# A change to a kernel

A Trainium2 kernel in Tile for eight cores. Each change is traced through the code before it is run; then its result is given, and at the end why.

## The inputs

From the reference program:

~~~python
kernel_name = 'mk_conv_seq_d2_conv_nchw512_3912d8'
~~~

The reference program's inputs, by name, type and shape, before any split over the cores:

~~~text
x: bfloat16 [8, 512, 32, 32]
L0_conv_Wq: bfloat16 [512, 512]
L0_conv_bq: bfloat16 [512]
L0_conv_Wk: bfloat16 [512, 512]
L0_conv_bk: bfloat16 [512]
L0_conv_Wv: bfloat16 [512, 512]
L0_conv_bv: bfloat16 [512]
L0_conv_Wo: bfloat16 [512, 512]
L0_conv_bo: bfloat16 [512]
L0_conv_Wsp: bfloat16 [8, 512]
L0_conv_bsp: bfloat16 [8]
L0_conv_Wse1: bfloat16 [32, 512]
L0_conv_bse1: bfloat16 [32]
L0_conv_Wse2: bfloat16 [512, 32]
L0_conv_bse2: bfloat16 [512]
L0_conv_gamma: bfloat16 [512]
L0_conv_beta: bfloat16 [512]
L1_conv_PE: bfloat16 [32, 32, 32]
L1_conv_Wq: bfloat16 [256, 512]
L1_conv_bq: bfloat16 [256]
L1_conv_Wk: bfloat16 [256, 512]
L1_conv_bk: bfloat16 [256]
L1_conv_Wv: bfloat16 [512, 512]
L1_conv_bv: bfloat16 [512]
L1_conv_W1: bfloat16 [512, 512]
L1_conv_b1: bfloat16 [512]
L1_conv_W2: bfloat16 [512, 512]
L1_conv_b2: bfloat16 [512]
~~~

## The kernel

This version passes the check below.

~~~python
import math
from contextlib import ExitStack
import ml_dtypes
import numpy as np
from concourse import mybir
from concourse.libnrt import PhysicalAddress, get_dma_mask_from_physical, logical_to_physical_core_id
BF = mybir.dt.bfloat16
F32 = mybir.dt.float32
AF = mybir.ActivationFunctionType
OP = mybir.AluOpType
AX = mybir.AxisListType
NT = 8
CT = 4
H = 8
def input_shard_spec():
    return {"x": (("core_a", "core_b", "hbm"), None, None, None)}
def _pool_tables():
    n = np.arange(1024)
    r, c = n // 32, n % 32
    pm = np.zeros((1024, 49), np.float32)
    up = np.zeros((49, 1024), np.float32)
    for i in range(7):
        r0, r1 = math.floor(i * 32 / 7), math.ceil((i + 1) * 32 / 7)
        for j in range(7):
            c0, c1 = math.floor(j * 32 / 7), math.ceil((j + 1) * 32 / 7)
            pm[(r >= r0) & (r < r1) & (c >= c0) & (c < c1), i * 7 + j] = 1.0
    cell = (r * 7 // 32) * 7 + (c * 7 // 32)
    up[cell, n] = 1.0
    return pm, up
SCALE0 = 0.125
SCALE1 = 1.0 / math.sqrt(32.0)
def send_piece(tc, cc, sem, dst_ap, src_ap, first, stores):
    for arm in tc.SwitchCoreId([mybir.EngineType.Pool, mybir.EngineType.SP], n=256):
        rank = arm.logical % 8
        if rank == 0:
            if first:
                cc.wait_entry_barrier(synchronizes=[dst_ap(None)])
            inc = 0
            for r in range(1, 8):
                src = logical_to_physical_core_id(arm.logical + r, arm.node_id_4, trn_type="TRN2")
                inc += bin(get_dma_mask_from_physical(src, arm.pa.phys)).count("1")
            cc.wait_inc(sem, inc, acquire=[dst_ap(None)])
            stores()
        else:
            dst = logical_to_physical_core_id(arm.logical - rank, arm.node_id_4, trn_type="TRN2")
            pa = PhysicalAddress.from_phys(dst, node_id=arm.node_id_4)
            cc.remote_dma(dst_ap(rank), src_ap, remote_sem=sem, pid=pa.pnc, routing_id=pa.rid,
                          dma_engine_mask=get_dma_mask_from_physical(arm.pa.phys, dst))
def kernel(tc, ins, outs):
    nc = tc.nc
    out = outs[0]
    pm_np, up_np = _pool_tables()
    pm_d = nc.inline_tensor(np.ascontiguousarray(pm_np.reshape(8, 128, 49).transpose(1, 0, 2)), name="pm_tab")
    up_d = nc.inline_tensor(up_np.astype(ml_dtypes.bfloat16), name="up_tab")
    id_d = nc.inline_tensor(np.eye(128).astype(ml_dtypes.bfloat16), name="id_tab")
    hm_np = np.zeros((128, 2), np.float32)
    for i in range(2):
        hm_np[(np.arange(128) % 64) // 32 == i, i] = 1.0
    hmask_d = nc.inline_tensor(hm_np, name="hmask_tab")
    def mm(*a, **k):
        return tc.keep_in_program_order(nc.tensor.matmul(*a, **k))
    def trn(*a):
        return tc.keep_in_program_order(nc.tensor.transpose(*a))
    with ExitStack() as es:
        cp = es.enter_context(tc.sbuf_pool(name="const", bufs=1))
        ep = es.enter_context(tc.sbuf_pool(name="epool", bufs=14))
        sp = es.enter_context(tc.sbuf_pool(name="small", bufs=2))
        ps_av = es.enter_context(tc.psum_pool(name="ps_av", bufs=1))
        ps0 = ExitStack()
        ps_s = ps0.enter_context(tc.psum_pool(name="ps_s0", bufs=2))
        ps_pj = ps0.enter_context(tc.psum_pool(name="ps_pj", bufs=2))
        def slot(dt=F32):
            return ps_s.tile([128, 2, 512] if dt == F32 else [128, 4, 512], dt, tag="s", name="s")
        def bank(dt=F32):
            if ps_pj is None:
                return slot(dt)
            return ps_pj.tile([128, 1, 512] if dt == F32 else [128, 2, 512], dt, tag="pj", name="pj")
        xs = cp.tile([128, CT, 1024], BF, name="xs", tag="tx")
        xin = ins["x"].rearrange("b (t p) h w -> p (b t) (h w)", p=128)
        for t in range(CT):
            (nc.sync if t % 2 == 0 else nc.scalar).dma_start(out=xs[:, t, :], in_=xin[:, t, :])
        wse1 = cp.tile([32, 512], BF, name="wse1")
        nc.sync.dma_start(out=wse1[:], in_=ins["L0_conv_Wse1"][:, :])
        ident = cp.tile([128, 128], BF, name="ident")
        nc.scalar.dma_start(out=ident[:], in_=id_d[:, :])
        wse2 = cp.tile([128, CT, 32], BF, name="wse2")
        nc.scalar.dma_start(out=wse2[:], in_=ins["L0_conv_Wse2"].rearrange("(t p) j -> p t j", p=128))
        wT = {}
        for nm in ["L0_conv_Wq", "L0_conv_Wk", "L0_conv_Wv", "L0_conv_Wo", "L1_conv_Wq", "L1_conv_Wk",
                   "L1_conv_Wv", "L1_conv_W1", "L1_conv_W2"]:
            ro = ins[nm].shape[0]
            w = cp.tile([128, CT, ro], BF, name="wT_" + nm, tag="tw_" + nm)
            nc.sync.dma_start_transpose(out=w[:, :, :], in_=ins[nm][:, :])
            wT[nm] = w
        col = {}
        vcols = {}
        def load_vecs(tag, vecs):
            n = sum(k for _, k in vecs)
            vrow = cp.tile([n, 128], BF, name="vrow" + tag)
            o = 0
            for name, k in vecs:
                if k == 2:
                    for c in range(2):
                        for d in range(2):
                            nc.gpsimd.dma_start(out=vrow[o:o + 2, d * 64 + c * 32:d * 64 + c * 32 + 32],
                                                in_=ins[name].rearrange("(k c d e) -> c d k e", k=2, c=2, d=2)[c, d])
                else:
                    nc.gpsimd.dma_start(out=vrow[o:o + k, :], in_=ins[name].rearrange("(k p) -> k p", p=128))
                col[name] = (tag, o)
                o += k
            return vrow
        def turn_vecs(tag, vrow):
            n = vrow.shape[0]
            p = bank(BF)
            trn(p[:, 0, 0:n], vrow[:, :], ident[0:n, 0:n])
            vcols[tag] = cp.tile([128, n], F32, name="vcol" + tag)
            nc.vector.tensor_copy(vcols[tag][:], p[:, 0, 0:n])
        def vc(name, t, k=1):
            tag, o = col[name]
            return vcols[tag][:, o + t:o + t + k]
        vrow_a = load_vecs("a", [("L0_conv_bse2", 4), ("L0_conv_bq", 4), ("L0_conv_bk", 4)])
        bse1 = cp.tile([32, 1], BF, name="bse1")
        nc.gpsimd.dma_start(out=bse1[:], in_=ins["L0_conv_bse1"].rearrange("(p f) -> p f", f=1))
        wsp = cp.tile([8, 512], BF, name="wsp")
        nc.gpsimd.dma_start(out=wsp[:], in_=ins["L0_conv_Wsp"][:, :])
        rows = cp.tile([1, 512 * 2 + 8], BF, name="rows")
        nc.gpsimd.dma_start(out=rows[:, 1024:1032], in_=ins["L0_conv_bsp"].rearrange("(o f) -> o f", o=1))
        pm = cp.tile([128, NT, 49], F32, name="pm", tag="toT")
        nc.gpsimd.dma_start(out=pm[:], in_=pm_d[:, :, :])
        up = cp.tile([49, 1024], BF, name="up")
        nc.gpsimd.dma_start(out=up[:], in_=up_d[:, :])
        vrow_b = load_vecs("b", [("L0_conv_bv", 4), ("L0_conv_gamma", 4), ("L0_conv_beta", 4), ("L1_conv_b1", 4),
                                 ("L1_conv_b2", 4), ("L1_conv_bq", 2), ("L1_conv_bk", 2)])
        for i, nm in enumerate(["L0_conv_bo", "L1_conv_bv"]):
            nc.gpsimd.dma_start(out=rows[:, 512 * i:512 * (i + 1)], in_=ins[nm].rearrange("(o f) -> o f", o=1))
        hmask = cp.tile([128, 2], F32, name="hmask")
        nc.gpsimd.dma_start(out=hmask[:], in_=hmask_d[:, :])
        k1 = cp.tile([128, 2, 1024], BF, name="k1")
        for t in range(2):
            for j in range(4):
                nc.gpsimd.dma_start(out=k1[32 * j:32 * j + 32, t, :], in_=ins["L1_conv_PE"].rearrange("d h w -> d (h w)"))
        ones = cp.tile([1, 128], BF, name="ones")
        nc.vector.memset(ones[:], 1.0)
        e8 = cp.tile([1, 128], BF, name="e8")
        nc.vector.memset(e8[:], 0.0)
        nc.vector.memset(e8[:, 8:9], 1.0)
        xpow = cp.tile([128, 1], F32, name="xpow")
        nc.vector.memset(xpow[:], -0.5)
        mrow = cp.tile([128, 1024], BF, name="mrow")
        mv = cp.tile([128, CT, 128], BF, name="mv")
        psum_x = cp.tile([128, CT], F32, name="psum_x")
        xf = cp.tile([128, CT, 1024], BF, name="xf", tag="txf")
        for t in range(CT):
            nc.vector.tensor_scalar(xf[:, t, :], xs[:, t, :], 1.0, 0.0, OP.mult, OP.add, accum_out=psum_x[:, t:t + 1])
        w_ps = slot(BF)
        for t in range(CT):
            trn(w_ps[:, 0, t * 32:(t + 1) * 32], wse1[:, t * 128:(t + 1) * 128], ident[0:32, 0:32])
        for t in range(CT):
            trn(w_ps[0:32, 2, t * 128:(t + 1) * 128], wse2[:, t, :], ident[:, :])
        wse1T = cp.tile([128, CT, 32], BF, name="wse1T")
        nc.scalar.copy(wse1T[:], w_ps[:, 0, 0:128].rearrange("p (t k) -> p t k", t=CT))
        wse2T = cp.tile([32, 512], BF, name="wse2T")
        nc.scalar.copy(wse2T[:], w_ps[0:32, 2, :])
        turn_vecs("a", vrow_a)
        w3_ps = slot(BF)
        for t in range(CT):
            trn(w3_ps[:, 0, t * 8:t * 8 + 8], wsp[:, t * 128:(t + 1) * 128], ident[0:8, 0:8])
        wspT = cp.tile([128, CT, 8], BF, name="wspT")
        nc.scalar.copy(wspT[:], w3_ps[:, 0, 0:32].rearrange("p (t k) -> p t k", t=CT))
        pooled = cp.tile([128, CT], BF, name="pooled")
        nc.vector.tensor_scalar(pooled[:], psum_x[:], 1.0 / 1024, None, OP.mult)
        h_ps = slot()
        for t in range(CT):
            mm(h_ps[0:32, 0, 0:1], wse1T[:, t, :], pooled[:, t:t + 1], start=t == 0, stop=t == CT - 1)
        h1 = cp.tile([32, 1], BF, name="h1")
        nc.vector.tensor_scalar(h1[:], h_ps[0:32, 0, 0:1], bse1[:], 0.0, OP.add, OP.max)
        for t in range(CT):
            mm(h_ps[:, 1, t:t + 1], wse2T[:, t * 128:(t + 1) * 128], h1[:], start=True, stop=True)
        cw = cp.tile([128, CT], F32, name="cw")
        nc.vector.tensor_tensor(cw[:], h_ps[:, 1, 0:CT], vc("L0_conv_bse2", 0, 4), OP.add)
        nc.scalar.activation(cw[:], cw[:], AF.Tanh, scale=0.5)
        nc.vector.tensor_scalar(cw[:], cw[:], 0.5, 0.5, OP.mult, OP.add)
        for t in (0, 3, 1, 2):
            if t == 3:
                nc.scalar.activation(xf[:, t, :], xs[:, t, :], AF.Copy, scale=cw[:, t:t + 1])
            else:
                nc.vector.tensor_scalar(xf[:, t, :], xs[:, t, :], cw[:, t:t + 1], None, OP.mult)
        sp_ps = slot()
        for n in range(NT):
            for t in range(CT):
                mm(sp_ps[:, 0, n * 8:n * 8 + 8], xs[:, t, n * 128:(n + 1) * 128], wspT[:, t, :],
                   start=(n == 0 and t == 0), stop=False, skip_group_check=True)
        for n in range(NT):
            mm(sp_ps[:, 0, n * 8:n * 8 + 8], ones[:, 0:128], rows[:, 1024:1032], start=False, stop=True, skip_group_check=True)
        th = cp.tile([128, 64], F32, name="th")
        nc.scalar.activation(th[:], sp_ps[:, 0, 0:64], AF.Tanh, scale=0.5)
        mgb = cp.tile([49, 8], BF, name="mgb")
        mtok = cp.tile([128, NT, H], F32, name="mtok")
        minv = cp.tile([128, NT, H], F32, name="minv")
        def mask_cells():
            p = bank()
            for n in range(NT):
                mm(p[0:49, 0, 0:8], pm[:, n, :], th[:, n * 8:n * 8 + 8], start=n == 0, stop=n == NT - 1)
            nc.vector.tensor_scalar(mgb[:], p[0:49, 0, 0:8], 0.0, None, OP.is_gt)
        def mask_tokens():
            p = bank()
            for n in range(NT):
                mm(p[:, 0, n * 8:n * 8 + 8], up[:, n * 128:(n + 1) * 128], mgb[:], start=True, stop=True)
            nc.vector.tensor_copy(mtok[:], p[:, 0, 0:64].rearrange("p (n h) -> p n h", n=NT))
            nc.vector.tensor_copy(v0[:, :, :, 64:65], mtok[:].unsqueeze(3))
            nc.vector.tensor_scalar(minv[:], mtok[:], -1.0, 1.0, OP.mult, OP.add)
        def mask_rows():
            nc.vector.memset(mrow[:], 1.0)
            for c in range(2):
                p = bank()
                mm(p[0:8, 0, :], mgb[:], up[:, c * 512:(c + 1) * 512], start=True, stop=True)
                nc.vector.tensor_scalar(mrow[0:8, c * 512:(c + 1) * 512], p[0:8, 0, :], -1.0, 1.0, OP.mult, OP.add)
        qk0 = cp.tile([128, 2, CT, 1024], BF, name="qk0", tag="tqk0")
        q0, k0 = qk0[:, 0], qk0[:, 1]
        v01 = cp.tile([128, NT * H * 65 + NT * 512], BF, name="v01", tag="tv01")
        v0 = v01[:, 0:NT * H * 65].rearrange("p (m h d) -> p m h d", m=NT, h=H)
        v1 = v01[:, NT * H * 65:].rearrange("p (m c) -> p m c", m=NT)
        est = cp.tile([128, 16, 2, 512], BF, name="est", tag="tbig")
        X1 = cp.tile([128, CT, 1024], BF, name="X1")
        qz = cp.tile([128, 2, 2, 1024], BF, name="qz")
        oT = cp.tile([128, CT, 1024], BF, name="oT", tag="toT")
        u9 = cp.tile([128, 512], BF, name="u9")
        bvb = cp.tile([128, 512], BF, name="bvb")
        wqk1 = {}
        denall = cp.tile([128, 2, CT, 2, 4], F32, name="denall")
        sum0 = cp.tile([128, CT, 4, 2, 2], F32, name="sum0")
        sum1 = cp.tile([128, CT, 4, 2], F32, name="sum1")
        def hsl(a):
            return slice(a * 512, (a + 1) * 512)
        def proj0(p, b, dst, w, bn, t, c, act=False):
            for ct in range(CT):
                mm(p[:, b, :], wT[w][:, ct, t * 128:(t + 1) * 128], xf[:, ct, hsl(c)], start=ct == 0, stop=ct == CT - 1)
            yield
            if act:
                nc.scalar.activation(dst[:, t, hsl(c)], p[:, b, :], AF.Identity, bias=vc(bn, t))
            else:
                nc.vector.tensor_scalar(dst[:, t, hsl(c)], p[:, b, :], vc(bn, t), None, OP.add)
        def q_0(p, b, t, c, act=False):
            return proj0(p, b, q0, "L0_conv_Wq", "L0_conv_bq", t, c, act)
        def k_0(p, b, t, c, act=False):
            return proj0(p, b, k0, "L0_conv_Wk", "L0_conv_bk", t, c, act)
        def v_0(p, b, m):
            for ct in range(CT):
                mm(p[:, b, :], xf[:, ct, m * 128:(m + 1) * 128], wT["L0_conv_Wv"][:, ct, :], start=ct == 0, stop=ct == CT - 1)
            yield
            mb = mtok[:, m, :].unsqueeze(2).to_broadcast([128, H, 64])
            nc.vector.tensor_tensor(v0[:, m, :, 0:64], p[:, b, :].rearrange("p (h d) -> p h d", h=H), mb, OP.mult)
            vdone.add(m)
        vdone = set()
        def mean_rows(p, b):
            xmean = cp.tile([128, CT], BF, name="xmean")
            nc.vector.tensor_tensor(xmean[:], pooled[:], cw[:], OP.mult)
            for t in range(CT):
                for ct in range(CT):
                    mm(p[:, b, t:t + 1], wT["L0_conv_Wv"][:, ct, t * 128:(t + 1) * 128], xmean[:, ct:ct + 1],
                       start=ct == 0, stop=ct == CT - 1)
            yield
            nc.vector.memset(mv[:], 0.0)
            for t in range(CT):
                for j in range(2):
                    nc.vector.tensor_copy(mv[64 * j:64 * j + 64, t, 2 * t + j:2 * t + j + 1], p[64 * j:64 * j + 64, b, t:t + 1])
                nc.vector.tensor_copy(mv[:, t, 8:9], vc("L0_conv_bv", t))
        def u_rows(p, b):
            for ct in range(CT):
                mm(p[:, b, :], mv[:, ct, :], wT["L0_conv_Wo"][:, ct, :], start=ct == 0, stop=False)
            mm(p[:, b, :], e8[:], rows[:, 0:512], start=False, stop=True)
            yield
            nc.vector.tensor_copy(u9[:], p[:, b, :])
        def bv_rows(p, b):
            mm(p[:, b, :], ones[:, 0:128], rows[:, 512:1024], start=True, stop=True)
            yield
            nc.vector.tensor_copy(bvb[:], p[:, b, :])
        def prep_l1():
            for nm in ("L1_conv_Wq", "L1_conv_Wk"):
                w = cp.tile([128, CT, 256], BF, name="wp_" + nm)
                src = wT[nm][:].rearrange("p t (k c d e) -> p t k c d e", k=2, c=2, d=2)
                dst = w[:].rearrange("p t (k d c e) -> p t k d c e", k=2, c=2, d=2)
                for t in range(CT):
                    for k in range(2):
                        for c in range(2):
                            nc.gpsimd.tensor_copy(dst[:, t, k, :, c, :], src[:, t, k, c, :, :])
                wqk1[nm] = w
            for t in range(2):
                for i in range(2):
                    nc.vector.tensor_scalar(qz[:, t, i, :], k1[:, t, :], vc("L1_conv_bq", t), hmask[:, i:i + 1], OP.add, OP.mult)
                nc.vector.tensor_scalar(k1[:, t, :], k1[:, t, :], vc("L1_conv_bk", t), None, OP.add)
        at = {}
        atT = {}
        yn = {}
        def half_tiles(a):
            at[a] = cp.tile([128, 4, 512], BF, name=f"at{a}", tag="tat")
            atT[a] = cp.tile([128, CT, 512], BF, name=f"atT{a}", tag=f"tatT{a}")
            yn[a] = cp.tile([128, 4, 512], BF, name=f"yn{a}", tag="tyn")
        def s_0(u):
            a, t, m = u
            s = slot()
            ms = slice(m * 128, (m + 1) * 128)
            for j in range(2):
                mm(s[:, j, :], k0[64 * j:64 * j + 64, t, ms], q0[64 * j:64 * j + 64, t, hsl(a)], start=True, stop=True)
            e = ep.tile([128, 2, 512], BF, tag="e", name="e")
            nc.scalar.activation(e[:], s[:], AF.Exp, scale=SCALE0)
            return e
        def av_0(a, t, m, e, av):
            for n in range(4):
                for j in range(2):
                    mm(av[:, j, n * 65:n * 65 + 65], e[:, j, n * 128:(n + 1) * 128], v0[:, m, 2 * t + j, :],
                       start=(m == 0 and n == 0), stop=m == NT - 1, skip_group_check=True)
        def fin_0(a, t, av):
            avv = av[:, :, 0:260].rearrange("p b (n d) -> p b n d", n=4)
            den = denall[:, a, t]
            mi = minv[:, 4 * a:4 * a + 4, 2 * t:2 * t + 2].rearrange("p n h -> p h n")
            mk = mtok[:, 4 * a:4 * a + 4, 2 * t:2 * t + 2].rearrange("p n h -> p h n")
            nc.vector.tensor_tensor(den, avv[:, :, :, 64], mi, OP.add)
            r = sp.tile([128, 2, 4], F32, tag="r", name="r")
            nc.vector.reciprocal(r[:], den)
            nc.vector.tensor_tensor(r[:], r[:], mk, OP.mult)
            nc.vector.tensor_tensor(
                at[a][:, :, t * 128:(t + 1) * 128].rearrange("p n (h d) -> p h n d", h=2), avv[:, :, :, 0:64],
                r[:].unsqueeze(3).to_broadcast([128, 2, 4, 64]), OP.mult)
        def tr_at(p, b, a, t):
            for n in range(4):
                trn(p[:, b, n * 128:(n + 1) * 128], at[a][:, n, t * 128:(t + 1) * 128], ident[:])
            yield
            nc.vector.tensor_copy(atT[a][:, t, :], p[:, b, :])
        def wo_ln(p, b, a, n):
            ns = slice((4 * a + n) * 128, (4 * a + n + 1) * 128)
            y = p[:, b, :]
            mm(y, mrow[:, ns], u9[:], start=True, stop=False, skip_group_check=True)
            for ct in range(CT):
                mm(y[:, ct * 128:(ct + 1) * 128], xf[:, ct, ns], ident[:], start=False, stop=False, skip_group_check=True)
            for ct in range(CT):
                mm(y, atT[a][:, ct, n * 128:(n + 1) * 128], wT["L0_conv_Wo"][:, ct, :], start=False, stop=ct == CT - 1, skip_group_check=True)
            yield
            st = sp.tile([128, 6], F32, tag="st", name="st")
            nc.vector.bn_stats(st[:], y)
            mvv = sp.tile([128, 2], F32, tag="mvv", name="mvv")
            nc.vector.bn_aggr(mvv[:], st[:])
            rs = sp.tile([128, 1], F32, tag="rs", name="rs")
            nc.vector.tensor_scalar(rs[:], mvv[:, 1:2], 1e-5, None, OP.add)
            nc.gpsimd.tensor_tensor(rs[:], rs[:], xpow[:], OP.pow)
            nc.vector.tensor_scalar(yn[a][:, n, :], y, mvv[:, 0:1], rs[:], OP.subtract, OP.mult)
        def tr_x1(p, b, a, ct):
            for n in range(4):
                trn(p[:, b, n * 128:(n + 1) * 128], yn[a][:, n, ct * 128:(ct + 1) * 128], ident[:])
            yield
            nc.vector.tensor_scalar(X1[:, ct, hsl(a)], p[:, b, :], vc("L0_conv_gamma", ct), vc("L0_conv_beta", ct), OP.mult, OP.add)
        def proj1(p, b, nm, t, c):
            for ct in range(CT):
                mm(p[:, b, :], wqk1[nm][:, ct, t * 128:(t + 1) * 128], X1[:, ct, hsl(c)], start=ct == 0, stop=ct == CT - 1)
        def q_1(p, b, t, c):
            proj1(p, b, "L1_conv_Wq", t, c)
            yield
            for i in range(2):
                qd = qz[:, t, i, hsl(c)]
                nc.vector.scalar_tensor_tensor(qd, p[:, b, :], hmask[:, i:i + 1], qd, OP.mult, OP.add)
        def k_1(p, b, t, c):
            proj1(p, b, "L1_conv_Wk", t, c)
            yield
            nc.vector.tensor_tensor(k1[:, t, hsl(c)], p[:, b, :], k1[:, t, hsl(c)], OP.add)
        def v_1(p, b, m):
            for ct in range(CT):
                mm(p[:, b, :], X1[:, ct, m * 128:(m + 1) * 128], wT["L1_conv_Wv"][:, ct, :], start=ct == 0, stop=ct == CT - 1)
            yield
            nc.vector.tensor_tensor(v1[:, m, :], p[:, b, :], bvb[:], OP.add)
        def s_1pair(hp, m, c, e):
            t, i = divmod(hp, 2)
            s = slot()
            ms = slice(m * 128, (m + 1) * 128)
            for j in range(2):
                mm(s[:, j, :], k1[64 * j:64 * j + 64, t, ms], qz[64 * j:64 * j + 64, t, i, hsl(c)], start=True, stop=True)
            nc.scalar.activation(e, s[:], AF.Exp, scale=SCALE1)
        def sums(hp, m, e, part):
            for j in range(2):
                jk = sp.tile([128, 512], BF, tag="jk", name="jk", bufs=1)
                nc.vector.tensor_scalar(jk[:], e[:, j, :], 1.0, 0.0, OP.mult, OP.add, accum_out=sum0[:, hp, m, j, part:part + 1])
        def s_1full(hp, m):
            t, i = divmod(hp, 2)
            ms = slice(m * 128, (m + 1) * 128)
            s = [slot(), slot()]
            for c in range(2):
                for j in range(2):
                    mm(s[j][:, c, :], k1[64 * j:64 * j + 64, t, ms], qz[64 * j:64 * j + 64, t, i, hsl(c)], start=True, stop=True)
            es_ = []
            for j in range(2):
                e = ep.tile([128, 2, 512], BF, tag="e", name="e")
                nc.scalar.activation(e[:], s[j][:], AF.Exp, scale=SCALE1, accum_out=sum1[:, hp, m - 4, j:j + 1])
                es_.append(e)
            return es_
        vn = {}
        def vscale0(hp):
            sm = sp.tile([128, 4, 2], F32, tag="sm", name="sm")
            nc.vector.tensor_tensor(sm[:], sum0[:, hp, :, :, 0], sum0[:, hp, :, :, 1], OP.add)
            nc.vector.reciprocal(sm[:], sm[:])
            w = cp.tile([128, 8, 2, 64], BF, tag="tw_L1_conv_W" + "qk"[hp % 2], name="vn")
            nc.vector.tensor_tensor(w[:, 0:4], v1[:, 0:4, hp * 128:(hp + 1) * 128].rearrange("p m (h d) -> p m h d", h=2),
                                    sm[:].unsqueeze(3).to_broadcast([128, 4, 2, 64]), OP.mult)
            vn[hp] = w
        def vscale1(hp, m):
            sm = sp.tile([128, 2], F32, tag="sm1", name="sm1")
            nc.vector.reciprocal(sm[:], sum1[:, hp, m - 4, :])
            nc.vector.tensor_tensor(vn[hp][:, m], v1[:, m, hp * 128:(hp + 1) * 128].rearrange("p (h d) -> p h d", h=2),
                                    sm[:].unsqueeze(2).to_broadcast([128, 2, 64]), OP.mult)
        def av_1(hp, m, ea, eb, av):
            for c in range(2):
                for j, e in enumerate((ea[c], eb[c])):
                    mm(av[64 * j:64 * j + 64, c, :], vn[hp][:, m, j, :], e, start=m == 0, stop=m == NT - 1)
        def fin_1(hp, c, av, act):
            (nc.scalar.copy if act else nc.vector.tensor_copy)(oT[:, hp, hsl(c)], av[:, c, :])
        def chunk(*work, dt=F32):
            if ps_pj is not None and (dt == F32 or len(work) > 2):
                per = 1 if dt == F32 else 2
                for i in range(0, len(work), per):
                    p = bank(dt)
                    parts = [f(p, b, *args) for b, (f, *args) in enumerate(work[i:i + per])]
                    for g in parts:
                        next(g)
                    for g in parts:
                        next(g, None)
                return
            p = bank(dt)
            parts = [f(p, b, *args) for b, (f, *args) in enumerate(work)]
            for g in parts:
                next(g)
            for g in parts:
                next(g, None)
        half_tiles(0)
        L0U = [(a, t, m) for a in range(2) for t in range(CT) for m in range(NT)]
        bg = {
            0: [lambda: chunk((v_0, 0), (v_0, 1))],
            1: [lambda: chunk((k_0, 1, 0), (k_0, 1, 1))],
            2: [lambda: chunk((q_0, 1, 0), (v_0, 2))],
            3: [lambda: chunk((v_0, 3), (v_0, 4))],
            4: [lambda: chunk((v_0, 5), (k_0, 2, 0))],
            5: [lambda: chunk((v_0, 6), (k_0, 2, 1))],
            6: [lambda: chunk((v_0, 7), (q_0, 2, 0))],
            8: [lambda: turn_vecs("b", vrow_b), lambda: chunk((k_0, 3, 0),)],
            9: [lambda: chunk((k_0, 3, 1),), prep_l1],
            10: [lambda: chunk((q_0, 3, 0),)],
            11: [mask_rows, lambda: chunk((mean_rows,),)],
            12: [lambda: chunk((q_0, 0, 1),)],
            13: [lambda: chunk((u_rows,), (bv_rows,))],
            14: [lambda: chunk((q_0, 1, 1),), lambda: chunk((tr_at, 0, 0), (tr_at, 0, 1), dt=BF)],
            16: [lambda: half_tiles(1), lambda: chunk((q_0, 2, 1),)],
            17: [lambda: chunk((tr_at, 0, 2), (tr_at, 0, 3), dt=BF)],
            18: [lambda: chunk((wo_ln, 0, 0), (wo_ln, 0, 1))],
            19: [lambda: chunk((wo_ln, 0, 2), (wo_ln, 0, 3))],
            20: [lambda: chunk((q_0, 3, 1),)],
            21: [lambda: chunk(*[(tr_x1, 0, ct) for ct in range(CT)], dt=BF)],
            23: [lambda: chunk((k_1, 0, 0), (q_1, 0, 0))],
            25: [lambda: chunk((k_1, 1, 0), (q_1, 1, 0))],
            27: [lambda: chunk((v_1, 0), (v_1, 1))],
            28: [lambda: chunk((tr_at, 1, 0), (tr_at, 1, 1), dt=BF)],
            29: [lambda: chunk((v_1, 2), (v_1, 3))],
            33: [lambda: chunk((tr_at, 1, 2), (tr_at, 1, 3), dt=BF)],
            34: [lambda: chunk((wo_ln, 1, 0), (wo_ln, 1, 1))],
            35: [lambda: chunk((wo_ln, 1, 2), (wo_ln, 1, 3))],
            37: [lambda: chunk(*[(tr_x1, 1, ct) for ct in range(CT)], dt=BF)],
            38: [lambda: chunk((q_1, 0, 1), (q_1, 1, 1))],
            39: [lambda: chunk((k_1, 0, 1),)],
            41: [lambda: chunk((v_1, 4), (v_1, 5))],
            43: [lambda: chunk((v_1, 6), (v_1, 7))],
            46: [lambda: chunk((k_1, 1, 1),)],
        }
        def pump(i):
            for f in bg.pop(i, ()):
                f()
        pend = []
        cur = {}
        def do_av0(limit, keep):
            n = 0
            while pend and n < limit and len(pend) > keep and pend[0][2] in vdone:
                a, t, m, e = pend.pop(0)
                if m == 0:
                    if n:
                        pump(ses)
                    cur["av"] = ps_av.tile([128, 2, 512], F32, tag="av", name="av")
                av_0(a, t, m, e, cur["av"])
                if m == NT - 1:
                    fin_0(a, t, cur["av"])
                n += 1
        ses = 0
        chunk((q_0, 0, 0), (k_0, 0, 0, True))
        for s_i in range(32):
            for u in L0U[2 * s_i:2 * s_i + 2]:
                pend.append((*u, s_0(u)))
            if s_i == 0:
                mask_cells()
                chunk((k_0, 0, 1, True),)
                mask_tokens()
            do_av0(3, 2)
            pump(ses)
            ses += 1
        ps0.close()
        ps_s = es.enter_context(tc.psum_pool(name="ps_s1", bufs=3))
        ps_pj = None
        for s_i in range(8):
            for k in range(2):
                hp, m = divmod(2 * s_i + k, 4)
                s_1pair(hp, m, 0, est[:, hp * 4 + m])
            do_av0(2, 0)
            pump(ses)
            if s_i >= 4:
                sums(0, s_i - 4, est[:, s_i - 4], 0)
            ses += 1
        assert not pend
        eb = {}
        for hp in range(CT):
            for s_i in range(2):
                for m in (2 * s_i, 2 * s_i + 1):
                    e = ep.tile([128, 2, 512], BF, tag="e", name="e")
                    s_1pair(hp, m, 1, e[:])
                    eb[hp, m] = e
                    sums(hp, m, e, 1)
                if hp:
                    for m in ((5, 6), (7,))[s_i]:
                        ea, ebb = eb[hp - 1, m]
                        av_1(hp - 1, m, (ea[:, 0, :], ea[:, 1, :]), (ebb[:, 0, :], ebb[:, 1, :]), cur["av"])
                    if s_i == 1:
                        for c in range(2):
                            fin_1(hp - 1, c, cur["av"], False)
                pump(ses)
                ses += 1
            vscale0(hp)
            for m in range(4, 8):
                eb[hp, m] = s_1full(hp, m)
                vscale1(hp, m)
                if hp < CT - 1:
                    sums(hp + 1, m - 4, est[:, hp * 4 + m], 0)
                if m == 4:
                    cur["av"] = ps_av.tile([128, 2, 512], F32, tag="av", name="av")
                for mm_ in ({4: (), 5: (0, 1), 6: (2, 3, 4), 7: (5,)} if hp == CT - 1 else {4: (), 5: (), 6: (0, 1), 7: (2, 3, 4)})[m]:
                    if mm_ < 4:
                        a0, a1 = est[:, hp * 4 + mm_], eb[hp, mm_]
                        av_1(hp, mm_, (a0[:, 0, :], a1[:, 0, :]), (a0[:, 1, :], a1[:, 1, :]), cur["av"])
                    else:
                        ea, ebb = eb[hp, mm_]
                        av_1(hp, mm_, (ea[:, 0, :], ea[:, 1, :]), (ebb[:, 0, :], ebb[:, 1, :]), cur["av"])
                pump(ses)
                ses += 1
        mj = sp.tile([1, 1], F32, tag="mj", name="mj")
        tc.keep_in_program_order(nc.scalar.activation(mj[:], xpow[0:1, :], AF.Mish))
        for m in (6, 7):
            ea, ebb = eb[CT - 1, m]
            av_1(CT - 1, m, (ea[:, 0, :], ea[:, 1, :]), (ebb[:, 0, :], ebb[:, 1, :]), cur["av"])
        assert not bg, bg
        for c in range(2):
            fin_1(CT - 1, c, cur["av"], c == 1)
        hm = cp.tile([128, CT, 1024], BF, name="hm", tag="tx")
        fin = cp.tile([128, 4, CT, 256], BF, name="fin", tag="txf")
        big = cp.tile([128, 2, 7, CT, 256], BF, name="recv01", tag="tbig")
        r2 = cp.tile([128, 7, CT, 256], BF, name="recv2", tag="tqk0")
        r3 = cp.tile([128, 7, CT, 256], BF, name="recv3", tag="tv01")
        recv = [big[:, 0], big[:, 1], r2[:], r3[:]]
        with tc.collective(replica_groups=[list(range(8))], shared_outs=[big[:], r2[:], r3[:]], sems=4) as cc:
            def quarter(w, src, qt, evac):
                p = slot()
                qs = slice(qt * 256, (qt + 1) * 256)
                for oc in range(CT):
                    for ct in range(CT):
                        mm(p[:, oc // 2, (oc % 2) * 256:(oc % 2) * 256 + 256], wT[w][:, ct, oc * 128:(oc + 1) * 128], src[:, ct, qs],
                           start=ct == 0, stop=ct == CT - 1)
                for oc in range(CT):
                    evac(oc, qs, p[:, oc // 2, (oc % 2) * 256:(oc % 2) * 256 + 256])
            def w1(qt):
                quarter("L1_conv_W1", oT, qt, lambda oc, qs, po: nc.scalar.activation(
                    hm[:, oc, qs], po, AF.Mish, bias=vc("L1_conv_b1", oc)))
            def w2(qt):
                quarter("L1_conv_W2", hm, qt, lambda oc, qs, po: nc.vector.scalar_tensor_tensor(
                    fin[:, qt, oc, :], po, vc("L1_conv_b2", oc), X1[:, oc, qs], OP.add, OP.add))
            w1(0)
            for qt in range(4):
                qs = slice(qt * 256, (qt + 1) * 256)
                if qt < 3:
                    w1(qt + 1)
                w2(qt)
                def stores(qt=qt, qs=qs):
                    for r in range(8):
                        nc.sync.dma_start(
                            out=out[r].rearrange("(t p) h w -> p t (h w)", p=128)[:, :, qs],
                            in_=fin[:, qt] if r == 0 else recv[qt][:, r - 1])
                send_piece(tc, cc, cc.sems[qt],
                           lambda rank, qt=qt: recv[qt] if rank is None else recv[qt][:, rank - 1].rearrange("p t n -> p (t n)"),
                           fin[:, qt].rearrange("p t n -> p (t n)"), qt == 0, stores)
~~~

## The check

Each version is built for the chip and then run in the instruction-level simulator with its race detector on. The run must end, and the outputs must be finite and agree with the reference within bounds. A version can fail by a data race, a semaphore race, a deadlock, NaN or inf, wrong values, a read of memory that it has not written, or a refusal by the build. The simulator fills memory that was never written with NaN and refuses most reads of bytes that still belong to an earlier tile. Tile gives a tile its slot at its first write; tiles of one tag take their slots in the order in which the code first writes them, while other ready work may be reordered; a deadlock over slots is found when the kernel is built.

## Change 1, to the kernel above

~~~diff
--- before.py
+++ after.py
@@ -75,6 +75,10 @@
             if ps_pj is None:
                 return slot(dt)
             return ps_pj.tile([128, 1, 512] if dt == F32 else [128, 2, 512], dt, tag="pj", name="pj")
+        def warm(n, src):
+            p = slot()
+            for _ in range(n):
+                mm(p[:, 0, :], src[:, 0:128], src, start=True, stop=True)
         xs = cp.tile([128, CT, 1024], BF, name="xs", tag="tx")
         xin = ins["x"].rearrange("b (t p) h w -> p (b t) (h w)", p=128)
         for t in range(CT):
@@ -152,6 +156,7 @@
         xf = cp.tile([128, CT, 1024], BF, name="xf", tag="txf")
         for t in range(CT):
             nc.vector.tensor_scalar(xf[:, t, :], xs[:, t, :], 1.0, 0.0, OP.mult, OP.add, accum_out=psum_x[:, t:t + 1])
+        warm(7, xs[:, 0, 0:512])
         w_ps = slot(BF)
         for t in range(CT):
             trn(w_ps[:, 0, t * 32:(t + 1) * 32], wse1[:, t * 128:(t + 1) * 128], ident[0:32, 0:32])
@@ -167,6 +172,7 @@
             trn(w3_ps[:, 0, t * 8:t * 8 + 8], wsp[:, t * 128:(t + 1) * 128], ident[0:8, 0:8])
         wspT = cp.tile([128, CT, 8], BF, name="wspT")
         nc.scalar.copy(wspT[:], w3_ps[:, 0, 0:32].rearrange("p (t k) -> p t k", t=CT))
+        warm(5, xs[:, 2, 0:512])
         pooled = cp.tile([128, CT], BF, name="pooled")
         nc.vector.tensor_scalar(pooled[:], psum_x[:], 1.0 / 1024, None, OP.mult)
         h_ps = slot()
@@ -430,41 +436,51 @@
                 next(g, None)
         half_tiles(0)
         L0U = [(a, t, m) for a in range(2) for t in range(CT) for m in range(NT)]
+        def work(*w, dt=F32):
+            return lambda: chunk(*w, dt=dt)
         bg = {
-            0: [lambda: chunk((v_0, 0), (v_0, 1))],
-            1: [lambda: chunk((k_0, 1, 0), (k_0, 1, 1))],
-            2: [lambda: chunk((q_0, 1, 0), (v_0, 2))],
-            3: [lambda: chunk((v_0, 3), (v_0, 4))],
-            4: [lambda: chunk((v_0, 5), (k_0, 2, 0))],
-            5: [lambda: chunk((v_0, 6), (k_0, 2, 1))],
-            6: [lambda: chunk((v_0, 7), (q_0, 2, 0))],
-            8: [lambda: turn_vecs("b", vrow_b), lambda: chunk((k_0, 3, 0),)],
-            9: [lambda: chunk((k_0, 3, 1),), prep_l1],
-            10: [lambda: chunk((q_0, 3, 0),)],
-            11: [mask_rows, lambda: chunk((mean_rows,),)],
-            12: [lambda: chunk((q_0, 0, 1),)],
-            13: [lambda: chunk((u_rows,), (bv_rows,))],
-            14: [lambda: chunk((q_0, 1, 1),), lambda: chunk((tr_at, 0, 0), (tr_at, 0, 1), dt=BF)],
-            16: [lambda: half_tiles(1), lambda: chunk((q_0, 2, 1),)],
-            17: [lambda: chunk((tr_at, 0, 2), (tr_at, 0, 3), dt=BF)],
-            18: [lambda: chunk((wo_ln, 0, 0), (wo_ln, 0, 1))],
-            19: [lambda: chunk((wo_ln, 0, 2), (wo_ln, 0, 3))],
-            20: [lambda: chunk((q_0, 3, 1),)],
-            21: [lambda: chunk(*[(tr_x1, 0, ct) for ct in range(CT)], dt=BF)],
-            23: [lambda: chunk((k_1, 0, 0), (q_1, 0, 0))],
-            25: [lambda: chunk((k_1, 1, 0), (q_1, 1, 0))],
-            27: [lambda: chunk((v_1, 0), (v_1, 1))],
-            28: [lambda: chunk((tr_at, 1, 0), (tr_at, 1, 1), dt=BF)],
-            29: [lambda: chunk((v_1, 2), (v_1, 3))],
-            33: [lambda: chunk((tr_at, 1, 2), (tr_at, 1, 3), dt=BF)],
-            34: [lambda: chunk((wo_ln, 1, 0), (wo_ln, 1, 1))],
-            35: [lambda: chunk((wo_ln, 1, 2), (wo_ln, 1, 3))],
-            37: [lambda: chunk(*[(tr_x1, 1, ct) for ct in range(CT)], dt=BF)],
-            38: [lambda: chunk((q_1, 0, 1), (q_1, 1, 1))],
-            39: [lambda: chunk((k_1, 0, 1),)],
-            41: [lambda: chunk((v_1, 4), (v_1, 5))],
-            43: [lambda: chunk((v_1, 6), (v_1, 7))],
-            46: [lambda: chunk((k_1, 1, 1),)],
+            0: [work((v_0, 0), (v_0, 1))],
+            1: [work((k_0, 1, 0), (k_0, 1, 1))],
+            2: [work((q_0, 1, 0), (v_0, 2))],
+            3: [work((v_0, 3), (v_0, 4))],
+            4: [work((v_0, 5),)],
+            5: [work((v_0, 6), (k_0, 2, 0))],
+            6: [work((v_0, 7), (k_0, 2, 1))],
+            7: [work((q_0, 2, 0),)],
+            8: [work((k_0, 3, 0),), lambda: turn_vecs("b", vrow_b)],
+            9: [work((k_0, 3, 1),), prep_l1],
+            10: [work((q_0, 3, 0),)],
+            12: [mask_rows, work((tr_at, 0, 0), (tr_at, 0, 1), dt=BF)],
+            13: [work((q_0, 0, 1),)],
+            14: [work((mean_rows,),), work((bv_rows,),)],
+            15: [work((u_rows,),)],
+            16: [lambda: half_tiles(1), work((q_0, 1, 1),)],
+            17: [work((tr_at, 0, 2), (tr_at, 0, 3), dt=BF)],
+            18: [work((wo_ln, 0, 0),)],
+            19: [work((wo_ln, 0, 1),)],
+            20: [work((wo_ln, 0, 2),)],
+            21: [work((wo_ln, 0, 3),)],
+            22: [work((q_0, 2, 1),)],
+            23: [work(*[(tr_x1, 0, ct) for ct in range(CT)], dt=BF)],
+            24: [work((k_1, 0, 0),)],
+            25: [work((q_1, 0, 0),)],
+            26: [work((q_0, 3, 1),)],
+            27: [work((k_1, 1, 0),)],
+            28: [work((q_1, 1, 0),)],
+            29: [work((tr_at, 1, 0), (tr_at, 1, 1), dt=BF), work((v_1, 0),)],
+            30: [work((tr_at, 1, 2), dt=BF), work((v_1, 1),)],
+            31: [work((v_1, 2),)],
+            33: [work((tr_at, 1, 3), dt=BF)],
+            34: [work((wo_ln, 1, 0), (wo_ln, 1, 1))],
+            35: [work((wo_ln, 1, 2), (wo_ln, 1, 3))],
+            36: [work((v_1, 3),)],
+            37: [work(*[(tr_x1, 1, ct) for ct in range(CT)], dt=BF)],
+            38: [work((q_1, 0, 1),)],
+            39: [work((k_1, 0, 1),)],
+            40: [work((v_1, 4), (v_1, 5))],
+            42: [work((v_1, 6), (v_1, 7))],
+            43: [work((q_1, 1, 1),)],
+            45: [work((k_1, 1, 1),)],
         }
         def pump(i):
             for f in bg.pop(i, ()):
@@ -504,8 +520,9 @@
                 s_1pair(hp, m, 0, est[:, hp * 4 + m])
             do_av0(2, 0)
             pump(ses)
-            if s_i >= 4:
-                sums(0, s_i - 4, est[:, s_i - 4], 0)
+            if s_i >= 6:
+                for m in (2 * s_i - 12, 2 * s_i - 11):
+                    sums(0, m, est[:, m], 0)
             ses += 1
         assert not pend
         eb = {}
@@ -556,33 +573,41 @@
         r2 = cp.tile([128, 7, CT, 256], BF, name="recv2", tag="tqk0")
         r3 = cp.tile([128, 7, CT, 256], BF, name="recv3", tag="tv01")
         recv = [big[:, 0], big[:, 1], r2[:], r3[:]]
-        with tc.collective(replica_groups=[list(range(8))], shared_outs=[big[:], r2[:], r3[:]], sems=4) as cc:
-            def quarter(w, src, qt, evac):
+        with tc.collective(replica_groups=[list(range(8))], shared_outs=[big[:], r2[:], r3[:]], sems=6) as cc:
+            def quarter(w, src, qt, ocs, evac):
                 p = slot()
                 qs = slice(qt * 256, (qt + 1) * 256)
-                for oc in range(CT):
+                for i, oc in enumerate(ocs):
                     for ct in range(CT):
-                        mm(p[:, oc // 2, (oc % 2) * 256:(oc % 2) * 256 + 256], wT[w][:, ct, oc * 128:(oc + 1) * 128], src[:, ct, qs],
+                        mm(p[:, i // 2, (i % 2) * 256:(i % 2) * 256 + 256], wT[w][:, ct, oc * 128:(oc + 1) * 128], src[:, ct, qs],
                            start=ct == 0, stop=ct == CT - 1)
-                for oc in range(CT):
-                    evac(oc, qs, p[:, oc // 2, (oc % 2) * 256:(oc % 2) * 256 + 256])
+                for i, oc in enumerate(ocs):
+                    evac(oc, qs, p[:, i // 2, (i % 2) * 256:(i % 2) * 256 + 256])
             def w1(qt):
-                quarter("L1_conv_W1", oT, qt, lambda oc, qs, po: nc.scalar.activation(
+                quarter("L1_conv_W1", oT, qt, range(CT), lambda oc, qs, po: nc.scalar.activation(
                     hm[:, oc, qs], po, AF.Mish, bias=vc("L1_conv_b1", oc)))
-            def w2(qt):
-                quarter("L1_conv_W2", hm, qt, lambda oc, qs, po: nc.vector.scalar_tensor_tensor(
+            npiece = [0]
+            def w2(qt, ocs=range(CT)):
+                quarter("L1_conv_W2", hm, qt, ocs, lambda oc, qs, po: nc.vector.scalar_tensor_tensor(
                     fin[:, qt, oc, :], po, vc("L1_conv_b2", oc), X1[:, oc, qs], OP.add, OP.add))
-            w1(0)
-            for qt in range(4):
                 qs = slice(qt * 256, (qt + 1) * 256)
-                if qt < 3:
-                    w1(qt + 1)
-                w2(qt)
-                def stores(qt=qt, qs=qs):
+                os_ = slice(ocs[0], ocs[-1] + 1)
+                def stores():
                     for r in range(8):
                         nc.sync.dma_start(
-                            out=out[r].rearrange("(t p) h w -> p t (h w)", p=128)[:, :, qs],
-                            in_=fin[:, qt] if r == 0 else recv[qt][:, r - 1])
-                send_piece(tc, cc, cc.sems[qt],
-                           lambda rank, qt=qt: recv[qt] if rank is None else recv[qt][:, rank - 1].rearrange("p t n -> p (t n)"),
-                           fin[:, qt].rearrange("p t n -> p (t n)"), qt == 0, stores)
+                            out=out[r].rearrange("(t p) h w -> p t (h w)", p=128)[:, os_, qs],
+                            in_=fin[:, qt, os_] if r == 0 else recv[qt][:, r - 1, os_])
+                send_piece(tc, cc, cc.sems[npiece[0]],
+                           lambda rank: recv[qt][:, :, os_] if rank is None else recv[qt][:, rank - 1, os_].rearrange("p t n -> p (t n)"),
+                           fin[:, qt, os_].rearrange("p t n -> p (t n)"), npiece[0] == 0, stores)
+                npiece[0] += 1
+            w1(0)
+            w2(0, (0, 1))
+            w2(0, (2, 3))
+            w1(1)
+            w1(2)
+            w2(1)
+            w1(3)
+            w2(2)
+            w2(3, (0, 1))
+            w2(3, (2, 3))
~~~

### Trace

1. The hunks, in order.
 - `warm(n, src)`: takes a `slot()` (PSUM tag "s") and writes bank 0 of it `n` times; nothing reads it.
 - `warm(7, xs[:, 0, 0:512])` comes before `w_ps`; `warm(5, xs[:, 2, 0:512])` comes after `wspT`.
 - `work` wraps `chunk`; the `bg` table is redistributed over keys 0 to 45 (tags "pj", "s", "tat", "tyn").
 - `sums` of head pair 0 moves to `s_i >= 6`, two m per trip (`sum0`, `est`, `jk`).
 - The tail: `sems=6`, `quarter` takes `ocs`, `w2` sends its own piece, `npiece` counts pieces, and quarters 0 and 3 are split in two (`fin`, `recv`, `out`).

2. `warm`. `mm(p[:, 0, :], src[:, 0:128], src, ...)` has a 128x128 stationary operand, a 128x512 moving operand and 512 fp32 columns of output. Does it fit one bank? The Trainium skill's PSUM page limits a matmul output to one 2 KiB bank, and 512 fp32 is exactly that. `xs` is filled by the four input DMAs before the calls. Repeated `start=True` overwrites the same columns from one engine, and MATMULs complete in program order.

3. Could the extra slots lock up? The first-write order on tag "s" (two slots) becomes warm, `w_ps`, `w3_ps`, warm, `h_ps`, `sp_ps`. `turn_vecs` uses "pj". The second warm needs the slot of `w_ps`, freed by the two `nc.scalar.copy` reads, which need only earlier transposes. `h_ps` needs `w3_ps` free, after the `wspT` copy. Every wait points backwards. PSUM stays at 4 + 2 + 2 = 8 banks.

4. Layer 0 scores. Unit `(a, t, m)` is issued two per session, and `pump` follows the session's `s_0`.
 - a=0: t=1 starts at session 4, with k at 1 and q at 2. t=2 starts at 8, with `(k_0, 2, 0)` at 5, `(k_0, 2, 1)` at 6 and `(q_0, 2, 0)` at 7. t=3 starts at 12, with 8, 9 and 10.
 - a=1: sessions 16, 20, 24 and 28 need q halves produced at 13, 16, 22 and 26.
 All producers come first. Each of the eight `q_0`, `k_0` and `v_0` pieces occurs once.

5. Does the `vdone` gate let `pend` outgrow `bufs=14`? Values of m become ready at sessions 0 (0,1), 2 (2), 3 (3,4), 4 (5), 5 (6), 6 (7). Length of `pend` after the append, then after the pops: s0 2/2, s1 4/2, s2 4/4, s3 6/5, s4 7/5, s5 7/6, s6 8/7, s7 9/6, s8 8/5, s9 7/4, s10 6/3, s11 5/2, then 4/2. The peak is 9 of 14. At s7 the second pop has m == 0 with n == 1, so `pump(ses)` runs key 7 early. That is only `(q_0, 2, 0)`, whose inputs exist, and the later `pump(7)` finds nothing.

6. When does `fin_0` run? Total pops are 10 after s7, 16 after s9, 22 after s11, then 2s. So `fin_0(0, t)` falls at 7, 9, 12 and 16, and `fin_0(1, t)` at 20, 24, 28 and 32.
 - `tr_at` (0,0),(0,1) at 12 and (0,2),(0,3) at 17 follow these.
 - (1,0),(1,1) at 29, (1,2) at 30 and (1,3) at 33 also follow.
 `do_av0` runs before `pump` in each session, so nothing reads an unwritten part of `at`.

7. The single-slot tags. `at[1]` first writes "tat" at 20; the last read of `at[0]` is at 17. `yn[0]` is written at 18 to 21 and read by `tr_x1` at 23; `yn[1]` writes at 34. `half_tiles(1)` at 16 precedes `fin_0(1, 0)` at 20. No tile is needed while its predecessor still has readers to come.

8. The constants of `wo_ln`. `turn_vecs("b", ...)` runs at 8, before `prep_l1` at 9 and before `mean_rows` at 14, which reads `vc("L0_conv_bv", t)`. `mask_rows` runs at 12, and `u_rows` at 15 after `mean_rows` wrote `mv`. `wo_ln` at 18 therefore finds `u9`, `mrow` and all of `atT[0]`. `bv_rows` at 14 precedes the first `v_1` at 29.

9. Layer 1. X1 half 0 is complete at 23; `k_1` and `q_1` for half 0 run at 24, 25, 27 and 28, before `s_1pair` at 32. X1 half 1 is complete at 37; `q_1(0,1)` at 38 precedes session 40, and `k_1(0,1)` at 39 precedes `s_1full` at 42. Head pair 2's half 1 starts at 52, after 43 and 45. Is `v_1(3)` at 36 early enough? `vscale0(0)` comes after session 41, so yes. `vscale1(0, m)` for m=4..7 falls at 42 to 45, with `v_1` at 40 and 42. Each in-place update of `k1` and `qz` occurs once. Keys end at 45 and sessions reach 63, so `assert not bg` holds.

10. `chunk` with one BF item: `tr_at(1, 2)` at 30 takes a "pj" tile with b=0; `(1, 3)` at 33 has `ps_pj` None and takes a slot. The parameter name `work` inside `chunk` shadows the new helper only locally.

11. `sums`: s_i=6 gives m 0,1 and s_i=7 gives m 2,3. `est[:, 0..3]` was written at s_i 0 and 1. All four `sum0` entries of part 0 exist before `vscale0(0)`.

12. `quarter` with `ocs=(2, 3)`: i=0,1 uses columns 0:256 and 256:512 of bank 0. Does the second group's start harm the first? By the Trainium skill's PSUM page it clears written bits over the bank, not data. The first group of four matmuls has finished by then, so its sums remain. `evac` receives the true `oc`, so the bias, X1 and `fin` rows match.

13. The tail order is w1(0), w2(0) twice, w1(1), w1(2), w2(1), w1(3), w2(2), w2(3) twice. Each `hm` quarter is written by its `w1` before its `w2`. With three slots every wait is on an earlier evacuation.

14. The pieces. There are six `w2` calls and `sems=6`; `cc.sems[npiece[0]]` is taken at once, indices 0..5, one wait each. Does a half piece change the expected count? `inc` sums mask bits per peer, and each peer sends one `remote_dma` with that mask per semaphore, so the count is still one DMA's worth. `qt` and `os_` are locals of each call, so the lambdas bind correctly.

15. Shapes. For a half piece, `fin[:, qt, os_]` is [128, 2, 256] with t stride 256, so "p (t n)" is one run of 512. The receive side `recv[qt][:, rank - 1, os_]` matches, and so does `out[...][:, os_, qs]`. The acquired view `recv[qt][:, :, os_]` covers all seven reads that follow.

16. The entry barrier now synchronizes `recv[0][:, :, 0:2]`. Is the other half exposed? That half is sent by piece 1 and acquired through `cc.sems[1]` before its stores. The barrier still comes first on rank 0, and `shared_outs=[big[:], r2[:], r3[:]]` still declares the whole tiles. The collective's inner handling is not printed, so this is the residual doubt.

17. The weighing: production precedes use at every moved key, slot waits run backwards, and semaphores match pieces. The riskiest new access is the half-quarter receive. It is closed by `cc.wait_inc(sem, inc, acquire=[dst_ap(None)])` with a separate semaphore and matching `os_` per piece. The forecast is a pass.

Verdict before the run: it passes the check (chance of passing: 90 in 100).

### Result

The version passed the check.

## Why change 1 passed

A near version read memory that it had not written, or went out of bounds:

~~~text
concourse.bass_interp.WorkerFailure: Worker process crashed during simulation: 1 (exit code 1), 2 (exit code 1), 3 (exit code 1), 4 (exit code 1), 5 (exit code 1), 6 (exit code 1), 7 (exit code 1), 8 (exit code 1)
Worker 1 raised RuntimeError: Attempt to read data for sbuf tensor qk0_302 (id: 46) accessed memory that's uninitialized
(The other workers' errors are in this exception's `raised`, and on stderr.)
~~~

From that version to this one:

~~~diff
--- before.py
+++ after.py
@@ -445,11 +445,10 @@
             3: [work((v_0, 3), (v_0, 4))],
             4: [work((v_0, 5),)],
-            5: [work((v_0, 6),)],
-            6: [work((v_0, 7), (k_0, 2, 0))],
-            7: [work((k_0, 2, 1),)],
-            8: [work((q_0, 2, 0),), lambda: turn_vecs("b", vrow_b)],
-            9: [work((k_0, 3, 0),), prep_l1],
-            10: [work((k_0, 3, 1),)],
-            11: [work((q_0, 3, 0),)],
+            5: [work((v_0, 6), (k_0, 2, 0))],
+            6: [work((v_0, 7), (k_0, 2, 1))],
+            7: [work((q_0, 2, 0),)],
+            8: [work((k_0, 3, 0),), lambda: turn_vecs("b", vrow_b)],
+            9: [work((k_0, 3, 1),), prep_l1],
+            10: [work((q_0, 3, 0),)],
             12: [mask_rows, work((tr_at, 0, 0), (tr_at, 0, 1), dt=BF)],
             13: [work((q_0, 0, 1),)],
~~~

The easiest place to break was layer 0's score order. Session 8 issues `s_0` for units 16 and 17, that is (0, 2, 0) and (0, 2, 1), before that session's `do_av0` and `pump(ses)`. Both read `q0[64 * j:64 * j + 64, t, hsl(a)]` with t=2, a=0. Only `(q_0, 2, 0)` writes those bytes, so it must stand at key 7 or lower. The line that keeps it right is `7: [work((q_0, 2, 0),)],`.

The near version had `8: [work((q_0, 2, 0),), ...]`: one session late, because pumping follows the scores. Its message, uninitialized data in `qk0_302`, fits: `q0` and `k0` are the halves of `qk0`. The message does not name the instruction. By elimination it is the q half, since there `(k_0, 2, 0)` at 6 and `(k_0, 2, 1)` at 7 were in time, and t=3 starts at session 12, after keys 9, 10 and 11.

The deciding rule is in the code and the message: bytes of a tile that the core itself computes must be written by an earlier-traced instruction before a matmul reads them, and Tile does not supply a producer traced later.

On a chip. No chip run of this version is shown, and a pass in the simulator leaves that open.

The trace in hindsight. The forecast was right. Step 4 decided it: it put the start of t=2 at session 8 and `(q_0, 2, 0)` at 7, the margin the near version lacked. Recounts agree: `pend` peaks at 9 of 14; pops total 10, 16 and 22, then 2s; `fin_0` falls at 7, 9, 12, 16, 20, 24, 28, 32; six pieces for `sems=6`; PSUM 4 + 2 + 2 banks. Step 16 rested on the collective's unprinted internals; the pass settles its doubt for the simulator only. Steps 14 and 17 hold because `wait_inc` only declares the count, and rank 0's later reads of the `acquire` buffers wait for it. No second fault was named.

To carry over. When background projections are moved between sessions, compare each producer's key with the first session that reads its slice, and require a strictly smaller key where the session issues its reads before its pump.
